# Rebalancing the start-up phase across the Scalar, Vector and Tensor engines: output-table turns, decay tables, projection order, and SiLU folded into the group-input copy

A Trainium2 kernel in raw Bass, reviewed for correctness before it was run.

## The reference

~~~python
import numpy as np
import jax
import jax.numpy as jnp
def _softmax(x, axis=-1):
    return jax.nn.softmax(x, axis=axis)
def _gelu(x):
    return jax.nn.gelu(x, approximate=True)
def _silu(x):
    return jax.nn.silu(x)
def _sigmoid(x):
    return jax.nn.sigmoid(x)
def _layernorm(x, axis=-1, eps=1e-05):
    m = jnp.mean(x, axis=axis, keepdims=True)
    v = jnp.var(x, axis=axis, keepdims=True)
    return (x - m) / jnp.sqrt(v + eps)
def _scatter_add(tgt, idx, src, axis=0):
    return tgt.at[idx].add(src)
def _segment_sum(src, seg, n):
    return jax.ops.segment_sum(src, seg, n)
kernel_name = 'mk_seq_postln_d1_jaxref_r8_41af75'
def setup_inputs(seed: int=0):
    np.random.seed(seed)
    _w = jnp.asarray
    def _L0_attn_setup():
        import jax, jax.numpy as jnp
        import numpy as np
        from jax import lax
        H = 256
        N = 8
        B, L, D_MODEL = (4, 512, 128)
        D_CONV = 4
        def _s4d_kernel(log_dt, log_A_real, A_imag, C_re, C_im, L):
            dt = jnp.exp(log_dt)
            A = -jnp.exp(log_A_real) + 1j * A_imag
            C = C_re + 1j * C_im
            dtA = dt[:, None] * A
            Ct = C * (jnp.exp(dtA) - 1.0) / A
            t = jnp.arange(L, dtype=jnp.float32)
            vand = jnp.exp(dtA[:, :, None] * t)
            return 2.0 * jnp.einsum('hn,hnl->hl', Ct, vand).real
        key = jax.random.key(seed)
        ks = jax.random.split(key, 10)
        hidden_states = jax.random.normal(ks[0], (B, L, D_MODEL), dtype=jnp.float32)
        W_in = jax.random.normal(ks[1], (2 * H, D_MODEL), dtype=jnp.float32) / np.sqrt(D_MODEL)
        conv_w = jax.random.normal(ks[2], (H, D_CONV), dtype=jnp.float32) / np.sqrt(D_CONV)
        conv_b = jax.random.normal(ks[3], (H,), dtype=jnp.float32) * 0.1
        u = jax.random.uniform(ks[4], (H,), dtype=jnp.float32)
        log_dt = jnp.log(0.001) + u * (jnp.log(0.1) - jnp.log(0.001))
        log_A_real = jnp.log(0.5 * jnp.ones((H, N), dtype=jnp.float32))
        A_imag = jnp.pi * jnp.broadcast_to(jnp.arange(N, dtype=jnp.float32), (H, N)).copy()
        C_re = jax.random.normal(ks[5], (H, N), dtype=jnp.float32)
        C_im = jax.random.normal(ks[6], (H, N), dtype=jnp.float32)
        D = jnp.ones((H,), dtype=jnp.float32)
        W_out = jax.random.normal(ks[7], (D_MODEL, H), dtype=jnp.float32) / np.sqrt(H)
        return dict(hidden_states=hidden_states, W_in=W_in, conv_w=conv_w, conv_b=conv_b, log_dt=log_dt, log_A_real=log_A_real, A_imag=A_imag, C_re=C_re, C_im=C_im, D=D, W_out=W_out)
    _L0_attn_in = _L0_attn_setup()
    def _L0_ffn_setup():
        import jax, jax.numpy as jnp
        import numpy as np
        D_MODEL = 128
        D_FF = 512
        NUM_EXPERTS = 8
        key = jax.random.key(seed)
        ks = jax.random.split(key, 8)
        scale_in = 1.0 / np.sqrt(D_MODEL)
        scale_ff = 1.0 / np.sqrt(D_FF)
        x = jax.random.normal(ks[0], (4, 256, D_MODEL), dtype=jnp.float32)
        gate_w = jax.random.uniform(ks[1], (NUM_EXPERTS, D_MODEL), jnp.float32, -scale_in, scale_in)
        gate_b = jax.random.uniform(ks[2], (NUM_EXPERTS,), jnp.float32, -scale_in, scale_in)
        expert_bias = jnp.zeros((NUM_EXPERTS,), dtype=jnp.float32)
        w1 = jax.random.uniform(ks[3], (NUM_EXPERTS, D_MODEL, D_FF), jnp.float32, -scale_in, scale_in)
        b1 = jax.random.uniform(ks[4], (NUM_EXPERTS, D_FF), jnp.float32, -scale_in, scale_in)
        w2 = jax.random.uniform(ks[5], (NUM_EXPERTS, D_FF, D_MODEL), jnp.float32, -scale_ff, scale_ff)
        b2 = jax.random.uniform(ks[6], (NUM_EXPERTS, D_MODEL), jnp.float32, -scale_ff, scale_ff)
        return {'x': x, 'gate_w': gate_w, 'gate_b': gate_b, 'expert_bias': expert_bias, 'w1': w1, 'b1': b1, 'w2': w2, 'b2': b2}
    _L0_ffn_in = _L0_ffn_setup()
    _d = {'L0_attn_hidden_states': _L0_attn_in['hidden_states'], 'L0_attn_W_in': _L0_attn_in['W_in'], 'L0_attn_conv_w': _L0_attn_in['conv_w'], 'L0_attn_conv_b': _L0_attn_in['conv_b'], 'L0_attn_log_dt': _L0_attn_in['log_dt'], 'L0_attn_log_A_real': _L0_attn_in['log_A_real'], 'L0_attn_A_imag': _L0_attn_in['A_imag'], 'L0_attn_C_re': _L0_attn_in['C_re'], 'L0_attn_C_im': _L0_attn_in['C_im'], 'L0_attn_D': _L0_attn_in['D'], 'L0_attn_W_out': _L0_attn_in['W_out'], 'L0_ffn_gate_w': _L0_ffn_in['gate_w'], 'L0_ffn_gate_b': _L0_ffn_in['gate_b'], 'L0_ffn_expert_bias': _L0_ffn_in['expert_bias'], 'L0_ffn_w1': _L0_ffn_in['w1'], 'L0_ffn_b1': _L0_ffn_in['b1'], 'L0_ffn_w2': _L0_ffn_in['w2'], 'L0_ffn_b2': _L0_ffn_in['b2']}
    _x0 = _d['L0_attn_hidden_states']
    _d['L0_attn_hidden_states'] = jax.random.normal(jax.random.fold_in(jax.random.key(seed), 1), (8, 512, 128), dtype=_x0.dtype)
    del _x0
    return _d
def reference(L0_attn_hidden_states, L0_attn_W_in, L0_attn_conv_w, L0_attn_conv_b, L0_attn_log_dt, L0_attn_log_A_real, L0_attn_A_imag, L0_attn_C_re, L0_attn_C_im, L0_attn_D, L0_attn_W_out, L0_ffn_gate_w, L0_ffn_gate_b, L0_ffn_expert_bias, L0_ffn_w1, L0_ffn_b1, L0_ffn_w2, L0_ffn_b2):
    def _L0_attn_ref(hidden_states, W_in, conv_w, conv_b, log_dt, log_A_real, A_imag, C_re, C_im, D, W_out):
        import jax, jax.numpy as jnp
        import numpy as np
        from jax import lax
        H = 256
        N = 8
        B, L, D_MODEL = (4, 512, 128)
        D_CONV = 4
        def _s4d_kernel(log_dt, log_A_real, A_imag, C_re, C_im, L):
            dt = jnp.exp(log_dt)
            A = -jnp.exp(log_A_real) + 1j * A_imag
            C = C_re + 1j * C_im
            dtA = dt[:, None] * A
            Ct = C * (jnp.exp(dtA) - 1.0) / A
            t = jnp.arange(L, dtype=jnp.float32)
            vand = jnp.exp(dtA[:, :, None] * t)
            return 2.0 * jnp.einsum('hn,hnl->hl', Ct, vand).real
        B, L, _ = hidden_states.shape
        xz = jnp.einsum('bld,ed->bel', hidden_states, W_in)
        x, z = jnp.split(xz, 2, axis=1)
        w = conv_w.shape[-1]
        xp = jnp.pad(x, ((0, 0), (0, 0), (w - 1, 0)))
        x = lax.conv_general_dilated(xp, conv_w[:, None, :], (1,), 'VALID', dimension_numbers=('NCH', 'OIH', 'NCH'), feature_group_count=x.shape[1])
        x = jax.nn.silu(x + conv_b[None, :, None])
        k = _s4d_kernel(log_dt, log_A_real, A_imag, C_re, C_im, L)
        n = 2 * L
        y = jnp.fft.irfft(jnp.fft.rfft(x, n=n) * jnp.fft.rfft(k, n=n), n=n)[..., :L]
        y = y + x * D[None, :, None]
        y = y * jax.nn.silu(z)
        return jnp.einsum('bhl,dh->bld', y, W_out)
    def _L0_ffn_ref(x, gate_w, gate_b, expert_bias, w1, b1, w2, b2):
        import jax, jax.numpy as jnp
        import numpy as np
        D_MODEL = 128
        D_FF = 512
        NUM_EXPERTS = 8
        gate_logits = jnp.einsum('bsd,ed->bse', x, gate_w) + gate_b + expert_bias
        top_idx = jnp.argmax(gate_logits, axis=-1)
        out = jnp.zeros_like(x)
        for e in range(NUM_EXPERTS):
            mask = (top_idx == e)[..., None].astype(x.dtype)
            h = jax.nn.relu(jnp.einsum('bsd,df->bsf', x, w1[e]) + b1[e])
            y = jnp.einsum('bsf,fd->bsd', h, w2[e]) + b2[e]
            out = out + mask * y
        return out
    x = L0_attn_hidden_states
    x = _layernorm(x + _L0_attn_ref(x, L0_attn_W_in, L0_attn_conv_w, L0_attn_conv_b, L0_attn_log_dt, L0_attn_log_A_real, L0_attn_A_imag, L0_attn_C_re, L0_attn_C_im, L0_attn_D, L0_attn_W_out), axis=-1)
    x = _layernorm(x + _L0_ffn_ref(x, L0_ffn_gate_w, L0_ffn_gate_b, L0_ffn_expert_bias, L0_ffn_w1, L0_ffn_b1, L0_ffn_w2, L0_ffn_b2), axis=-1)
    return x
_drawn_inputs = setup_inputs
def setup_inputs(seed=0):
    import zlib
    import numpy as np
    out = dict(_drawn_inputs(seed))
    spreads = {'L0_attn_log_A_real': (-0.6931471824645996, 0.2),
     'L0_attn_D': (1.0, 0.2),
     'L0_ffn_expert_bias': (0.0, 0.1)}
    factors = {'L0_ffn_b1': 2.802}
    for name, (base, spread) in spreads.items():
        noise = np.random.default_rng([zlib.crc32(name.encode()), seed]).standard_normal(out[name].shape)
        drawn = base * np.exp(spread * noise) if base else spread * noise
        out[name] = jnp.asarray(drawn.astype(out[name].dtype))
    for name, factor in factors.items():
        out[name] = (out[name] * factor).astype(out[name].dtype)
    return out
~~~

## The kernel before

This version passed the check below.

Parts that the change does not touch are left out, as marked.

~~~python
import math
from contextlib import ExitStack
import numpy as np
import concourse.bass as bass
from concourse import mybir
F32 = mybir.dt.float32
I32 = mybir.dt.int32
U32 = mybir.dt.uint32
ALU = mybir.AluOpType
ACT = mybir.ActivationFunctionType
AX = mybir.AxisListType
P = 128
BATCH, SEQ, DM = 8, 512, 128
CHAN, STATES, TAPS = 256, 8, 4
EXPERTS, DFF = 8, 512
TOKENS = BATCH * SEQ
CHUNK = P
CHUNKS = SEQ // CHUNK
TILES = TOKENS // P
PAIRS = TILES // 2
GH = 8
GROUPS = CHAN // GH
LAGS = CHUNKS - 1
SCOLS = LAGS * BATCH
KLEN = CHUNK + 1
KROW = 2 * CHUNK
BLOCKS = TILES + EXPERTS - 1
REGION = TOKENS + P
QUADS = TILES // 4
ROW = DM + 4
TOKEN_COL = DM
NO_TOKEN = 1 << 17
FCH = DFF // P
EPS = 1e-5
MAGIC = float(1.5 * 2 ** 23)
TWO_PI = 6.2831850
QUARTER = float(math.pi / 2)
TURN = float(1.0 / (2.0 * math.pi))
T_SLOTS = 8
LAG_ORDER = (3, 1, 2)
X_BANKS, Z_BANKS = (0, 1, 4, 5), (2, 3, 6, 7)
A_BATCH = 4
XPAD = TAPS - 1
EARLY = 14
ROWS_RING, OUT_RING, STAGE_RING, DEEP = 12, 8, 4, 4
# ... lines 46 to 53 left out
def build(nc, hidden_t, w_in_t, conv_w, conv_b, states, d_skip, w_out, gate_w_t,
          gate_b, expert_bias, w1, b1, w2, b2, out):
    kext = nc.dram_tensor("kernel_rows", [CHAN, KROW], F32).ap()
    rows_dram = nc.dram_tensor("decay_and_turns", [2, GH * STATES * GROUPS], F32).ap()
    toeplitz = bass.AP(kext.tensor, 0, [[1, P], [KROW, CHAN], [1, CHUNK]])
    spare = BLOCKS - TILES
    slots_dram = nc.dram_tensor("dispatched_rows", [EXPERTS * REGION + spare * P, ROW], F32).ap()
    out_rows = out.rearrange("b l d -> (b l) d")
    ctx = ExitStack()
    with ctx:
        def sb(name, shape, dt=F32):
            return ctx.enter_context(nc.sbuf_tensor(name, shape, dt))
        def sem(name):
            return ctx.enter_context(nc.semaphore(name))
        banks = ctx.enter_context(nc.psum_tensor("banks", [P, 8 * 512], F32))
        bank = [banks[:, i * 512:(i + 1) * 512] for i in range(8)]
        def backwards(i, at, count):
            return bass.AP(banks[:, :].tensor, i * 512 + at, [[8 * 512, P], [CHUNK, count], [-1, CHUNK]])
        X = sb("X", [P, CHAN, TILES])
        Z = sb("Z", [P, CHAN, TILES])
        BR = sb("BR", [P, 3 * 4096])
        CR = sb("CR", [P, GROUPS * KLEN])
        TR = sb("TR", [P, T_SLOTS * GH * CHUNK])
        RE = sb("RE", [P, 4096 + 3840])
        RW, EN = RE[:, 0:4096], RE[:, 4096:]
        Btab = BR[:, :].rearrange("p (m r n g) -> p m r n g", m=3, r=2, g=GROUPS)
        Ctab = CR[:, :].rearrange("p (g j) -> p g j", g=GROUPS)
        turnsC = BR[:, 0:GROUPS * KLEN].rearrange("p (g j) -> p g j", g=GROUPS)
        wholeC = BR[:, GROUPS * KLEN:2 * GROUPS * KLEN].rearrange("p (g j) -> p g j", g=GROUPS)
        Tring = TR[:, :].rearrange("p (s h u) -> p s h u", s=T_SLOTS, h=GH)
        Sel = TR[:, 0:1024].rearrange("p (g c) -> p g c", g=GROUPS)
        decay_row = RW[:, 0:2048]
        turns_row = RW[:, 2048:4096]
        decay = RE[:, 0:3 * 2048].rearrange("p (m c) -> p m c", m=LAGS)
        XT = sb("XT", [P, A_BATCH, XPAD + SEQ])
        Win = sb("Win", [P, 2 * CHAN])
        Wx = sb("Wx", [P, TAPS, CHAN])
        cbias = sb("cbias", [P, CHAN])
        BC = Wx[:, :, :].rearrange("p t c -> p (t c)").rearrange("p (k m c) -> p k m c", k=2, m=4)
        V = Win[:, 0:2 * GH * SCOLS].rearrange("p (k h c) -> p k h c", k=2, h=GH)
        cw_row = TR[0:1, 5120:5120 + TAPS * CHAN]
        one_row = TR[0:1, 6144:6144 + P]
        prm = EN[:, 2816:2976].rearrange("p (i g) -> p i g", i=5)
        sm = EN[:, 2048:2816].rearrange("p (i g) -> p i g", i=24)
        smt = EN[:, 3584:3584 + 2 * GROUPS].rearrange("p (i g) -> p i g", i=2)
        quarter = sb("quarter", [P, 1])
        tau = sb("tau", [P, LAGS])
        jrow = EN[:, 2976:2976 + KLEN]
        phase = sb("phase", [P, 1])
# ... lines 103 to 108 left out
        LATE = 2048 + 384
# ... lines 110 to 116 left out
        XG = EN[:, 2816:3328].rearrange("p (k h t) -> p k h t", k=2, h=GH)
        YT = EN[:, 3328:3840].rearrange("p (k c) -> p k c", k=2)
        GT = RW[:, 0:2048].rearrange("p (s k c) -> p s k c", s=2, k=4)
# ... lines 120 to 126 left out
        LG = EN[:, 3712:3744].rearrange("p (k e) -> p k e", k=4)
# ... lines 128 to 145 left out
        OH = EN[:, 0:64].rearrange("p (s k e) -> p s k e", s=2, e=EXPERTS)
# ... lines 147 to 152 left out
        XS = rows_home[:, 0:ROWS_RING * ROW].rearrange("p (s c) -> p s c", s=ROWS_RING)
        F = rows_home[:, 2048:2048 + OUT_RING * DM].rearrange("p (s c) -> p s c", s=OUT_RING)
        stage_home = Z[:, :, :].rearrange("p t c -> p (t c)")
        WS = stage_home[:, 0:STAGE_RING * DFF].rearrange("p (s c) -> p s c", s=STAGE_RING)
        HT = stage_home[:, 2048:2048 + DEEP * DFF].rearrange("p (s c) -> p s c", s=DEEP)
# ... lines 158 to 179 left out
        s_wx = sem("conv_weights_ready")
        s_const = sem("constants_ready")
        s_pstep = sem("pool_step")
        s_vstep = sem("vector_step")
        s_exp1 = sem("rates_ready")
        s_ang = sem("angles_ready")
        s_tanh = sem("tanh_ready")
        s_sin1 = sem("sines_ready")
        s_dec = sem("decay_rates_ready")
        s_rat = sem("ratio_ready")
        s_atan = sem("arctan_ready")
        s_hyp = sem("hypotenuse_ready")
        s_rows = sem("rows_written")
        s_rowl = sem("rows_broadcast")
        s_ce = sem("c_decay_ready")
        s_ct = sem("c_turns_ready")
        s_cs = sem("c_sines_ready")
        s_c = sem("c_table_ready")
        s_sel0 = sem("selectors_zeroed")
        s_sel = sem("selectors_ready")
        s_kp = sem("kernel_rows_summed")
        s_kx = sem("kernel_rows_ready")
        s_kd = sem("kernel_rows_stored")
        s_a = sem("projection_ready")
        s_xb = sem("x_biased")
        s_x = sem("x_ready")
        s_xg = sem("group_input_ready")
        s_tm = sem("toeplitz_multiplied")
        s_yt = sem("product_copied")
        s_cc = sem("output_table_ready")
        s_zs = sem("gates_ready")
        s_z = sem("z_ready")
        s_bt = sem("state_turns_ready")
        s_bw = sem("state_turns_step")
        s_bs = sem("state_sines_ready")
        s_be = sem("state_decay_ready")
        s_t = [sem(f"toeplitz_loaded{k}") for k in range(T_SLOTS)]
        s_bc = sem("group_tables_ready")
        s_s = sem("states_summed")
        s_v = sem("states_ready")
        s_y = sem("group_done")
# ... lines 221 to 259 left out
        LOG_DT, LOG_A, A_IM, C_RE, C_IM = range(5)
        (DT, EA, AR, AI, TURNS, TH, EM1, ER, CM1, WR, WI, T1, T2, PP, QQ, AXX, AYY, MX, RAT, PHI, AMP, DEN, T3,
         T4) = range(24)
        def block_of(step, behind):
            n = step - behind
            return n if 0 <= n < BLOCKS else None
        def table_values(engine, which, n, last):
            return nc.values_load_multi_w_load_instructions(
                which[0:1, n:n + 4], engines=[engine.engine], min_val=0, max_val=last)[1]
# ... lines 269 to 284 left out
        def _(sp):
# ... lines 286 to 294 left out
            sp.wait_ge(s_dec, 2)
            sp.dma_start(rows_dram[0, :].rearrange("(n g) -> n g", g=GROUPS), sm[0:64, AR, :]).then_inc(s_rows, 16)
            sp.dma_start(rows_dram[1, :].rearrange("(n g) -> n g", g=GROUPS), sm[0:64, TURNS, :]).then_inc(s_rows, 16)
            sp.wait_ge(s_rows, 32)
            sp.dma_start(decay_row, rows_dram[0:1, :].to_broadcast([P, 2048])).then_inc(s_rowl, 16)
            sp.dma_start(turns_row, rows_dram[1:2, :].to_broadcast([P, 2048])).then_inc(s_rowl, 16)
            for b in range(A_BATCH, BATCH):
                sp.wait_ge(s_a, (b - A_BATCH) * 2 + 2)
                load_batch(sp, b)
            sp.wait_ge(s_kx, 3)
            sp.dma_start(kext.rearrange("(j p) c -> p j c", p=P), Kx[:, :, :]).then_inc(s_kd, 16)
            sp.wait_ge(s_kd, 16)
            def load_toeplitz(r, k):
                group = r * T_SLOTS + k
                if not isinstance(r, int):
                    sp.wait_ge(s_tm, group - (T_SLOTS - 1))
                sp.dma_start(Tring[:, k, :, :], toeplitz[:, bass.ds(group * GH, GH), :]).then_inc(s_t[k], 16)
            for k in range(T_SLOTS):
                load_toeplitz(0, k)
            sp.wait_ge(s_xb, PAIRS)
            sp.dma_start(w_out_d, w_out).then_inc(s_wo, 16)
            with sp.Fori(1, GROUPS // T_SLOTS) as r:
# ... lines 317 to 336 left out
            for e in range(0, EXPERTS, 2):
                row = sp.value_load(tail[0:1, e:e + 1], min_val=0, max_val=EXPERTS * REGION - P)
                sp.dma_start(slots_dram[bass.ds(row, P), :], empty_row).then_inc(s_tails, 16)
            w1_rows = w1.rearrange("e d f -> (e d) f")
            last_row = EXPERTS * REGION + (spare - 1) * P
            def load_slots(n, row):
                slot, turn = n % ROWS_RING, n // ROWS_RING
                if turn:
                    old = n - ROWS_RING
                    sp.wait_ge(s_out[old % OUT_RING], (old // OUT_RING + 1) * 16)
                sp.dma_start(XS[:, slot, :], slots_dram[bass.ds(row, P), :]).then_inc(s_xs[slot], 16)
            def stage_weights(n, e):
                wait_past(sp, s_up, n - (STAGE_RING - 1))
                sp.dma_start(WS[:, n % STAGE_RING, :], w1_rows[bass.ds(e * P, P), :]).then_inc(s_ws[n % STAGE_RING], 16)
            sp.wait_ge(s_be2, 1)
            experts = table_values(sp, bexp, 0, EXPERTS - 1)
# ... lines 353 to 370 left out
        def _(pool):
# ... lines 372 to 383 left out
            pool.wait_ge(s_pstep, 3)
            nc.gpsimd.tensor_tensor(mask8[:, :], mask16[:, 0:GH], mask16[:, GH:2 * GH], ALU.add).then_inc(s_const, 1)
            nc.gpsimd.memset(Sel, 0.0).then_inc(s_sel0, 1)
            nc.gpsimd.memset(Kx[:, :, :], 0.0).then_inc(s_const, 1)
            nc.gpsimd.memset(ident[:, :], 1.0)
            nc.gpsimd.memset(epscol[:, :], EPS)
            nc.gpsimd.memset(quarter[:, :], QUARTER).then_inc(s_pstep, 1)
            pool.wait_ge(s_pstep, 4)
            nc.gpsimd.affine_select(out=ident[:, :], in_=ident[:, :], compare_op=ALU.is_equal, fill=0.0, base=0,
                                    pattern=[[-1, P]], channel_multiplier=1).then_inc(s_const, 1)
            def group_tables(r, k):
                g = r * 2 + k
# ... lines 396 to 398 left out
                nc.gpsimd.tensor_tensor(
                    BC[:, k, 0:LAGS, :].rearrange("p m (r n) -> p m r n", r=2),
                    Btab[:, :, :, :, one].rearrange("p m r n g -> p m r (n g)"),
                    falls.unsqueeze(2).to_broadcast([P, LAGS, 2, GH * STATES]), ALU.mult).then_inc(s_bc, 1)
            pool.wait_ge(s_c, 2)
            nc.gpsimd.memset(ones, 1.0)
# ... lines 405 to 407 left out
            nc.gpsimd.iota(brow, [[1, BLOCKS + 1]], base=0, channel_multiplier=0, allow_small_or_imprecise_dtypes=True)
            pool.wait_ge(s_a, PAIRS)
            nc.gpsimd.memset(before, 1.0).then_inc(s_cconst, 1)
            pool.wait_ge(s_cconst, 1)
            nc.gpsimd.affine_select(out=before, in_=before, compare_op=ALU.is_gt, fill=0.0, base=0, pattern=[[1, P]],
                                    channel_multiplier=-1).then_inc(s_cconst, 1)
            pool.wait_ge(s_bs, LAGS * 2)
            pool.wait_ge(s_be, LAGS)
            for k in range(2):
                group_tables(0, k)
# ... lines 418 to 447 left out
        def _(act):
# ... lines 449 to 452 left out
            nc.scalar.activation(sm[:, DT, :], prm[:, LOG_DT, :], ACT.Exp)
            nc.scalar.activation(sm[:, EA, :], prm[:, LOG_A, :], ACT.Exp).then_inc(s_exp1, 1)
            act.wait_ge(s_dec, 1)
            nc.scalar.activation(sm[:, TH, :], sm[:, AR, :], ACT.Tanh, scale=0.5).then_inc(s_tanh, 1)
            act.wait_ge(s_ang, 1)
            nc.scalar.activation(smt[:, :, :], smt[:, :, :], ACT.Sin, scale=TWO_PI).then_inc(s_sin1, 1)
            def c_decay(groups):
                for g in groups:
                    last = nc.scalar.activation(Ctab[:, g, :], jrow[:, :], ACT.Exp, scale=sm[:, AR, g:g + 1])
                last.then_inc(s_ce, 1)
            act.wait_ge(s_pad, 2)
            c_decay(range(EARLY))
            act.wait_ge(s_rat, 1)
            nc.scalar.activation(sm[:, PHI, :], sm[:, RAT, :], ACT.Arctan).then_inc(s_atan, 1)
            nc.scalar.activation(sm[:, T4, :], sm[:, T3, :], ACT.Sqrt).then_inc(s_hyp, 1)
            def keep_z(i, k):
                n = i * 4 + k
                act.wait_ge(s_a, n + 1)
                nc.scalar.activation(z_pairs[:, :, k % 2, :, bass.ds(i * 2 + k // 2, 1)].rearrange("p c j b -> p j (c b)"),
                                     bank[Z_BANKS[k]][:, :].rearrange("p (j c) -> p j c", j=2), ACT.Copy).then_inc(s_z, 1)
            def state_sines(i):
                for q, scale, bias in ((1, TWO_PI, 0.0), (0, -TWO_PI, quarter[:, :])):
                    rows = Btab[:, LAG_ORDER[i] - 1, q, :, :].rearrange("p n g -> p (n g)")
                    act.wait_ge(s_bt, i * 2 + 2)
                    nc.scalar.activation(rows, rows, ACT.Sin, scale=scale, bias=bias).then_inc(s_bs, 1)
            def state_decay(lag):
                nc.scalar.activation(decay[:, lag, :], decay_row, ACT.Exp, scale=tau[:, lag:lag + 1]).then_inc(s_be, 1)
            def c_sines(half):
                part = turnsC[:, half * 16:half * 16 + 16, :].rearrange("p g j -> p (g j)")
                act.wait_ge(s_ct, half + 1)
                nc.scalar.activation(part, part, ACT.Sin, scale=TWO_PI).then_inc(s_cs, 1)
            keep_z(0, 0)
            c_decay(range(EARLY, GROUPS))
            for k in range(1, 4):
                keep_z(0, k)
            c_sines(0)
            keep_z(1, 0)
            c_sines(1)
            keep_z(1, 1)
            keep_z(1, 2)
            act.wait_ge(s_const, 3)
            act.wait_ge(s_rowl, 32)
            state_sines(0)
            keep_z(1, 3)
            keep_z(2, 0)
            state_sines(1)
            keep_z(2, 1)
            keep_z(2, 2)
            keep_z(2, 3)
            keep_z(3, 0)
            state_sines(2)
            for lag in (2, 1, 0):
                state_decay(lag)
            def silu_x(r, rows):
                part = X[:, r * T_SLOTS * GH:(r + 1) * T_SLOTS * GH, :].rearrange("p c (q b) -> p (c q) b", b=BATCH)[:, :, rows]
                nc.scalar.activation(part, part, ACT.Silu).then_inc(s_x, 1)
            act.wait_ge(s_xb, PAIRS - 4)
            for r in range(GROUPS // T_SLOTS):
                silu_x(r, slice(0, BATCH - 2))
            for k in range(1, 4):
                keep_z(3, k)
            act.wait_ge(s_xb, PAIRS)
            silu_x(0, slice(BATCH - 2, BATCH))
            def group_input(r, k):
                g = r * 2 + k
                wait_past(act, s_tm, g - 1)
                nc.scalar.activation(XG[:, k, :, :], X[:, bass.ds(g * GH, GH), :], ACT.Copy).then_inc(s_xg, 1)
            def group_product(r, k):
                g = r * 2 + k
                wait_past(act, s_y, g - 1)
                nc.scalar.activation(BC[:, k, LAGS, :], Ctab[:, bass.ds(g, 1), 1:KLEN].rearrange("p g j -> p (g j)"),
                                     ACT.Copy).then_inc(s_cc, 1)
                act.wait_ge(s_tm, g + 1)
                later_first = backwards(k, CHUNK - 1, 2)
                nc.scalar.activation(YT[:, k, :].rearrange("p (j u) -> p j u", j=2), later_first, ACT.Copy).then_inc(s_yt, 1)
            act.wait_ge(s_x, GROUPS // T_SLOTS + 1)
            for k in range(2):
                group_input(0, k)
            for r in range(1, GROUPS // T_SLOTS):
                silu_x(r, slice(BATCH - 2, BATCH))
            act.wait_ge(s_x, 2 * (GROUPS // T_SLOTS))
            act.wait_ge(s_z, PAIRS)
            def gate_silu(r):
                part = Z[:, bass.ds(r * 2 * GH, 2 * GH), :].rearrange("p c t -> p (c t)")
                nc.scalar.activation(part, part, ACT.Silu).then_inc(s_zs, 1)
            def groups_and_gate(r):
                for k in range(2):
                    group_product(r, k)
                    group_input(r + 1, k)
                gate_silu(r + 1)
            gate_silu(0)
            groups_and_gate(0)
            with act.Fori(1, GROUPS // 2 - 1) as r:
                groups_and_gate(r)
            for k in range(2):
                group_product(GROUPS // 2 - 1, k)
            def copy_gated(s):
                at = quad_of(s, 0)
                if at:
                    n, slot, batch = at
                    wait_past(act, s_o, n * 4 - 4)
                    for j in range(2):
                        act.wait_ge(s_tp, n * 4 + (j * 2 + 2))
                        nc.scalar.activation(GT[:, slot, j * 2:j * 2 + 2, :].rearrange("p k c -> p (k c)"), bank[j],
                                             ACT.Copy).then_inc(s_gt, 1)
            def squares(s):
                at = quad_of(s, 1)
# ... lines 560 to 582 left out
            for e in range(1, EXPERTS, 2):
                row = act.value_load(tail[0:1, e:e + 1], min_val=0, max_val=EXPERTS * REGION - P)
                act.dma_start(slots_dram[bass.ds(row, P), :], empty_row).then_inc(s_tails, 16)
            def copy_slots(step):
                n = block_of(step, 0)
                if n is not None:
                    act.wait_ge(s_ep, n + 1)
                    wait_past(act, s_up, n - (DEEP - 1))
                    nc.scalar.activation(XsT[:, n % DEEP, :], bank[4 + n % 2][:, 0:P], ACT.Copy).then_inc(s_ext, 1)
            def expert_deviation(step):
                n = block_of(step, 3)
# ... lines 594 to 598 left out
            def bias_and_relu(step, experts):
                n = block_of(step, 1)
                if n is not None:
# ... lines 602 to 604 left out
                    for c in range(FCH):
                        last = nc.scalar.activation(HT[:, slot, c * P:c * P + P], bank[n % 4][:, c * P:c * P + P], ACT.Relu,
                                                    bias=B1[:, bass.ds(experts[n % 4] * FCH + c, 1)])
                    last.then_inc(s_ht, 1)
            act.wait_ge(s_b1, 16)
            act.wait_ge(s_be2, 1)
# ... lines 611 to 618 left out
        def _(dve):
            steps = [0]
            def done(instruction):
                steps[0] += 1
                instruction.then_inc(s_vstep, 1)
                dve.wait_ge(s_vstep, steps[0])
            tt = nc.vector.tensor_tensor
            ts = nc.vector.tensor_scalar
# ... lines 627 to 634 left out
            done(stt(v(AI), v(DT), TURN, prm[:, A_IM, :], ALU.mult, ALU.mult))
            nc.vector.tensor_copy(v(TURNS), v(AI)).then_inc(s_dec, 2)
            done(ts(smt[:, 1, :], v(AI), 0.5, None, ALU.mult))
            done(nc.vector.tensor_copy(smt[:, 0, :], v(AI)))
            done(ts(sm[:, T1:T1 + 2, :], smt[:, :, :], MAGIC, MAGIC, ALU.add, ALU.subtract))
            tt(smt[:, :, :], smt[:, :, :], sm[:, T1:T1 + 2, :], ALU.subtract).then_inc(s_ang, 1)
            dve.wait_ge(s_win, 16)
            dve.wait_ge(s_cwb, 2)
            for j in range(2):
                tt(Wx[:, j * 2:j * 2 + 2, :], Win[:, 0:CHAN].unsqueeze(1).to_broadcast([P, 2, CHAN]),
                   bank[6 + j][:, :].rearrange("p (t c) -> p t c", t=2), ALU.mult).then_inc(s_wx, 1)
            def bias(i, k):
                n = i * 4 + k
                dve.wait_ge(s_a, n + 1)
                b = bass.ds(i * 2 + k // 2, 1)
                tt(x_pairs[:, :, k % 2, :, b].rearrange("p c j b -> p j (c b)"),
                   bank[X_BANKS[k]][:, :].rearrange("p (j c) -> p j c", j=2),
                   cbias[:, :].unsqueeze(1).to_broadcast([P, 2, CHAN]), ALU.add).then_inc(s_xb, 1)
            def state_turns(i, step):
                lag = tau[:, LAG_ORDER[i] - 1:LAG_ORDER[i]]
                for half in range(2):
# ... lines 656 to 658 left out
                    if step:
                        dve.wait_ge(s_bw, i * 6 + ((step - 1) * 2 + half + 1))
                    if step == 0:
                        ts(cosine, row, lag, MAGIC, ALU.mult, ALU.add).then_inc(s_bw, 1)
                    elif step == 1:
                        ts(cosine, cosine, MAGIC, None, ALU.subtract).then_inc(s_bw, 1)
                    elif step == 2:
                        stt(sine, row, lag, cosine, ALU.mult, ALU.subtract).then_inc(s_bw, 1)
                    else:
                        stt(cosine, sine, -1.0, sine, ALU.mult, ALU.max).then_inc(s_bt, 1)
# ... lines 669 to 699 left out
            done(tt(v(T1), v(RAT), v(RAT), ALU.mult))
            ts(v(T3), v(T1), 1.0, None, ALU.add).then_inc(s_rat, 1)
            dve.wait_ge(s_rat, 1)
            done(tt(v(T1), v(EA), v(EA), ALU.mult))
# ... lines 704 to 706 left out
            done(stt(v(DEN), v(DEN), 2.0, v(MX), ALU.mult, ALU.mult))
            bias(0, 0)
            dve.wait_ge(s_atan, 1)
            done(ts(v(PHI), v(PHI), TURN, None, ALU.mult))
            def reflect(condition, about):
                done(ts(v(T2), v(PHI), -2.0, about, ALU.mult, ALU.add))
                done(tt(v(T2), v(T2), v(T1), ALU.mult))
                done(tt(v(PHI), v(PHI), v(T2), ALU.add))
            done(tt(v(T1), v(AYY), v(AXX), ALU.is_gt))
            reflect(T1, 0.25)
            done(ts(v(T1), v(PP), 0.0, None, ALU.is_lt))
            reflect(T1, 0.5)
            done(ts(v(T1), v(QQ), 0.0, None, ALU.is_lt))
            reflect(T1, 0.0)
            dve.wait_ge(s_const, 1)
            done(ts(v(PHI), v(PHI), phase[:, :], None, ALU.add))
            dve.wait_ge(s_hyp, 1)
            done(tt(v(AMP), v(T4), v(DEN), ALU.mult))
            dve.wait_ge(s_sel0, 1)
            at = bass.AP(TR[:, :].tensor, 0, [[T_SLOTS * GH * CHUNK, P], [4 * 32, GROUPS // 4], [32 + GH, 4], [1, GH]])
            tt(at, v(AMP).rearrange("p (a b) -> p a b", b=4).unsqueeze(3).to_broadcast([P, GROUPS // 4, 4, GH]),
               mask16[:, 0:GH].unsqueeze(1).unsqueeze(1).to_broadcast([P, GROUPS // 4, 4, GH]), ALU.mult).then_inc(s_sel, 1)
            def c_turns(half):
                for g in range(half * 16, half * 16 + 16):
                    last = ts(turnsC[:, g, :], jrow[:, :], sm[:, TURNS, g:g + 1], sm[:, PHI, g:g + 1], ALU.mult, ALU.add)
                done(last)
                part, whole = turnsC[:, half * 16:half * 16 + 16, :], wholeC[:, half * 16:half * 16 + 16, :]
                done(ts(whole, part, MAGIC, MAGIC, ALU.add, ALU.subtract))
                tt(part, part, whole, ALU.subtract).then_inc(s_ct, 1)
            def c_table(half):
                part = slice(half * 16, half * 16 + 16)
                dve.wait_ge(s_ce, 2)
                dve.wait_ge(s_cs, half + 1)
                tt(Ctab[:, part, :], Ctab[:, part, :], turnsC[:, part, :], ALU.mult).then_inc(s_c, 1)
            c_turns(0)
            bias(0, 1)
            bias(0, 2)
            c_turns(1)
            bias(0, 3)
            dve.wait_ge(s_ct, 2)
            dve.wait_ge(s_rowl, 32)
            state_turns(0, 0)
            state_turns(0, 1)
            c_table(0)
            bias(1, 0)
            state_turns(0, 2)
            c_table(1)
            bias(1, 1)
            state_turns(0, 3)
            bias(1, 2)
            dve.wait_ge(s_c, 2)
            state_turns(1, 0)
            state_turns(1, 1)
            bias(1, 3)
            state_turns(1, 2)
            bias(2, 0)
            state_turns(1, 3)
            bias(2, 1)
            dve.wait_ge(s_const, 2)
            dve.wait_ge(s_late, 64)
            dve.wait_ge(s_kp, 1)
            for j in range(2):
                nc.vector.tensor_copy(Kx[:, j:j + 1, 0:CHUNK], backwards(4 + j, CHUNK - 1, 1))\
                  .then_inc(s_kx, 1)
            dve.wait_ge(s_kx, 2)
            tt(Kx[:, :, CHUNK - 1], Kx[:, :, CHUNK - 1], dskip[:, :], ALU.add).then_inc(s_kx, 1)
            state_turns(2, 0)
            state_turns(2, 1)
            bias(2, 2)
            state_turns(2, 2)
            bias(2, 3)
            state_turns(2, 3)
            for k in range(4):
                bias(3, k)
            def states(r, k):
                g = r * 2 + k
                dve.wait_ge(s_s, g + 1)
                wait_past(dve, s_y, g - 1)
                stt(V[:, k, :, :], bank[6 + k][:, 0:GH * SCOLS].rearrange("p (h c) -> p h c", h=GH),
                    sm[:, AMP, bass.ds(g, 1)], mask8[:, :].unsqueeze(2).to_broadcast([P, GH, SCOLS]), ALU.mult, ALU.mult)\
                    .then_inc(s_v, 1)
            def output(r, k):
                g = r * 2 + k
                group = X[:, bass.ds(g * GH, GH), :].rearrange("p h t -> p (h t)")
                gates = Z[:, bass.ds(g * GH, GH), :].rearrange("p h t -> p (h t)")
                dve.wait_ge(s_zs, r + 1)
                dve.wait_ge(s_y, g + 1)
                tt(group, bank[4 + k][:, 0:GH * TILES], gates, ALU.mult).then_inc(s_yc, 1)
            dve.wait_ge(s_a, PAIRS)
            dve.wait_ge(s_const, 3)
            dve.wait_ge(s_late, 64)
            ts(centre[:, 0:DM], ident[:, :], 1.0 / DM, None, ALU.subtract).then_inc(s_ctr, 1)
            tt(gbias[:, 2, :], gbias[:, 0, :], gbias[:, 1, :], ALU.add).then_inc(s_ctr, 1)
            states(0, 0)
# ... lines 801 to 811 left out
            nc.vector.tensor_copy(Wo.rearrange("p j c -> p (j c)"), bank[3][:, 0:2 * (DM + EXPERTS)])\
              .then_inc(s_wox, 1)
            def scale(s):
                at = quad_of(s, 1)
                if at:
# ... lines 817 to 920 left out
            for step in range(2, BLOCKS + 3):
# ... lines 922 to 929 left out
                    normalize(old)
                if new is not None:
                    moments(new)
                    if new % 4 == 3 and new + 1 < BLOCKS:
                        experts = table_values(dve, bexp, new + 1, EXPERTS - 1)
        @block.tensor
        def _(pe):
            mm = nc.tensor.matmul
            def project(i, k):
                n = i * 4 + k
                batch = i * 2 + k // 2
                slot = batch % A_BATCH
                pe.wait_ge(s_xt[slot], (batch // A_BATCH + 1) * 16)
                wait_past(pe, s_xb, n - 3)
                wait_past(pe, s_z, n - 3)
                if k >= 2 and i == 2:
                    pe.wait_ge(s_kx, 2)
                for j in range(2):
                    chunk = k % 2 * 2 + j
                    for tap in range(TAPS):
                        at = chunk * CHUNK + tap
                        mm(bank[X_BANKS[k]][:, j * CHAN:(j + 1) * CHAN], XT[:, slot, at:at + CHUNK], Wx[:, tap, :],
                           start=(tap == 0), stop=(tap == TAPS - 1))
                    at = XPAD + chunk * CHUNK
                    last = mm(bank[Z_BANKS[k]][:, j * CHAN:(j + 1) * CHAN], XT[:, slot, at:at + CHUNK], Win[:, CHAN:],
                              start=True, stop=True)
                last.then_inc(s_a, 1)
            pe.wait_ge(s_one, 1)
            pe.wait_ge(s_cw, 16)
            for j in range(2):
                mm(bank[6 + j][:, :], one_row[:, :], cw_row[:, j * 512:j * 512 + 512], start=True, stop=True).then_inc(s_cwb, 1)
            pe.wait_ge(s_wx, 2)
            pe.wait_ge(s_pad, 1)
            steps = [(i, k) for i in range(4) for k in range(4)]
            for i, k in steps[:10]:
                project(i, k)
            pe.wait_ge(s_xb, 8)
            pe.wait_ge(s_sel, 1)
            pe.wait_ge(s_c, 2)
            for q in range(4):
                for strip in range(4):
                    for half in range(2):
                        g = half * 16 + strip * 4 + q
                        last = mm(bank[4 + half][strip * 32:strip * 32 + 32, 0:CHUNK], Sel[:, g, :], Ctab[:, g, 0:CHUNK],
                                  start=(q == 0), stop=(q == 3))
            last.then_inc(s_kp, 1)
            for i, k in steps[10:]:
                project(i, k)
            def mix(r, k):
                g = r * T_SLOTS + k
                s, yt = bank[6 + k % 2], bank[k % 2]
                xg = XG[:, k % 2, :, :]
                out_s = s[:, 0:GH * SCOLS].rearrange("p (h c) -> p h c", h=GH)
                pe.wait_ge(s_xg, g + 1)
                pe.wait_ge(s_bc, g + 1)
                wait_past(pe, s_v, g - 1)
                for lag in range(LAGS):
                    cols = SCOLS - lag * BATCH
                    last = mm(out_s[:, :, lag * BATCH:], BC[:, k % 2, lag, :], xg[:, :, 0:cols], start=(lag == 0),
                              stop=(lag == LAGS - 1))
                last.then_inc(s_s, 1)
                pe.wait_ge(s_t[k], (r + 1) * 16)
                wait_past(pe, s_yt, g - 1)
                for h in range(GH):
                    at, part = h // 4 * P, h % 4 * TILES
                    last = mm(yt[part:part + TILES, at:at + P], xg[:, h, :], Tring[:, k, h, :], start=True, stop=True)
                last.then_inc(s_tm, 1)
            def finish(r, k):
                g, slot = r * T_SLOTS + k, k % 2
# ... lines 999 to 1006 left out
                mm(y[:, 0:GH * TILES].rearrange("p (h t) -> p h t", h=GH)[:, :, BATCH:], BC[:, slot, LAGS, :],
                   V[:, slot, :, :], start=False, stop=True).then_inc(s_y, 1)
            pe.wait_ge(s_z, PAIRS)
            pe.wait_ge(s_kx, 2)
            pe.wait_ge(s_const, 3)
            mix(0, 0)
            for k in range(1, T_SLOTS):
# ... lines 1014 to 1025 left out
            for j in range(2):
                last = mm(bank[3][:, j * (DM + EXPERTS):(j + 1) * (DM + EXPERTS)], w_out_d[:, j * P:j * P + P], centre[:, :],
                          start=True, stop=True)
            last.then_inc(s_wop, 1)
            pe.wait_ge(s_yc, GROUPS)
            def transpose_gated(s):
                at = quad_of(s, 0)
                if at:
                    n, slot, batch = at
                    for k in range(4):
                        wait_past(pe, s_gt, n * 2 + (k // 2 - 1))
                        for j in range(2):
                            at = (k % 2) * 256 + j * P
                            last = nc.tensor.transpose(bank[k // 2][:, at:at + P], X[:, j * P:j * P + P, batch + k * BATCH],
                                                       ident[:, :])
                        last.then_inc(s_tp, 1)
            def output_projection(s):
                at = quad_of(s, 1)
                if at:
# ... lines 1045 to 1049 left out
                    for k in range(4):
# ... lines 1051 to 1053 left out
                        for j in range(2):
                            last = mm(projected(slot, k), GT[:, slot, k, j * P:j * P + P], Wo[:, j, :], start=False,
                                      stop=(j == 1))
                        last.then_inc(s_o, 1)
            def count(s):
                at = quad_of(s, 2)
# ... lines 1060 to 1083 left out
            def up(step):
                n = block_of(step, 1)
                if n is not None:
# ... lines 1087 to 1090 left out
                    for c in range(FCH):
                        last = mm(bank[n % 4][:, c * P:c * P + P], WS[:, stage, c * P:c * P + P], XsT[:, n % DEEP, :],
                                  start=True, stop=True)
                    last.then_inc(s_up, 1)
            def down(step, experts):
                n = block_of(step, 2)
                if n is not None:
# ... lines 1098 to 1100 left out
                    for c in range(FCH):
                        last = mm(bank[6 + n % 2][:, 0:P], HT[:, n % DEEP, c * P:c * P + P],
                                  W2[:, e, c * DM:(c + 1) * DM].rearrange("p e d -> p (e d)"),
                                  start=(c == 0), stop=(c == FCH - 1))
                    last.then_inc(s_dn, 1)
            experts = ()
            for step in range(BLOCKS + 2):
# ... lines 1108 to 1112 left out
_ORDER = ("hidden_t", "w_in_t", "conv_w", "conv_b", "states", "d_skip",
          "w_out", "gate_w_t", "gate_b", "expert_bias", "w1", "b1", "w2", "b2")
def kernel(**inputs):
# ... lines 1116 to 1147 left out
    for name in _ORDER:
        x = _np.ascontiguousarray(laid[name])
        arrays[name] = x
        args.append(nc.dram_tensor(name, x.shape, _mybir.dt.from_np(x.dtype), kind="ExternalInput").ap())
    args.append(nc.dram_tensor("out", (BATCH, SEQ, DM), F32, kind="ExternalOutput").ap())
# ... lines 1153 to 1156 left out
~~~

## The change

The change shortens the serial start-up before the grouped convolution loop. The Scalar engine now forms the output-table angles (`jrow * TURNS + PHI`) with `ACT.Identity` and computes one decay table early. The Vector engine keeps only the range reduction and starts the first state turns sooner, which a smaller `wholeC` allows. The kernel-row matmuls move from after ten projections to after thirteen. The separate in-place SiLU passes over X are dropped because `group_input` applies `ACT.Silu` while copying into XG.

~~~diff
--- before.py
+++ after.py
@@ -78,9 +78,9 @@
         RW, EN = RE[:, 0:4096], RE[:, 4096:]
         Btab = BR[:, :].rearrange("p (m r n g) -> p m r n g", m=3, r=2, g=GROUPS)
         Ctab = CR[:, :].rearrange("p (g j) -> p g j", g=GROUPS)
         turnsC = BR[:, 0:GROUPS * KLEN].rearrange("p (g j) -> p g j", g=GROUPS)
-        wholeC = BR[:, GROUPS * KLEN:2 * GROUPS * KLEN].rearrange("p (g j) -> p g j", g=GROUPS)
+        wholeC = BR[:, GROUPS * KLEN:GROUPS * KLEN + 16 * KLEN].rearrange("p (g j) -> p g j", g=16)
         Tring = TR[:, :].rearrange("p (s h u) -> p s h u", s=T_SLOTS, h=GH)
         Sel = TR[:, 0:1024].rearrange("p (g c) -> p g c", g=GROUPS)
         decay_row = RW[:, 0:2048]
         turns_row = RW[:, 2048:4096]
@@ -191,8 +191,10 @@
         s_hyp = sem("hypotenuse_ready")
         s_rows = sem("rows_written")
         s_rowl = sem("rows_broadcast")
         s_ce = sem("c_decay_ready")
+        s_cl = sem("c_turns_laid_out")
+        s_phi = sem("c_phase_ready")
         s_ct = sem("c_turns_ready")
         s_cs = sem("c_sines_ready")
         s_c = sem("c_table_ready")
         s_sel0 = sem("selectors_zeroed")
@@ -201,9 +203,8 @@
         s_kx = sem("kernel_rows_ready")
         s_kd = sem("kernel_rows_stored")
         s_a = sem("projection_ready")
         s_xb = sem("x_biased")
-        s_x = sem("x_ready")
         s_xg = sem("group_input_ready")
         s_tm = sem("toeplitz_multiplied")
         s_yt = sem("product_copied")
         s_cc = sem("output_table_ready")
@@ -480,58 +481,59 @@
             def c_sines(half):
                 part = turnsC[:, half * 16:half * 16 + 16, :].rearrange("p g j -> p (g j)")
                 act.wait_ge(s_ct, half + 1)
                 nc.scalar.activation(part, part, ACT.Sin, scale=TWO_PI).then_inc(s_cs, 1)
+            def c_turns(half):
+                act.wait_ge(s_phi, 1)
+                for g in range(half * 16, half * 16 + 16):
+                    last = nc.scalar.activation(turnsC[:, g, :], jrow[:, :], ACT.Identity, scale=sm[:, TURNS, g:g + 1],
+                                                bias=sm[:, PHI, g:g + 1])
+                last.then_inc(s_cl, 1)
             keep_z(0, 0)
+            act.wait_ge(s_rowl, 32)
+            state_decay(2)
+            c_turns(0)
+            keep_z(0, 1)
+            c_turns(1)
+            keep_z(0, 2)
+            keep_z(0, 3)
             c_decay(range(EARLY, GROUPS))
-            for k in range(1, 4):
-                keep_z(0, k)
+            keep_z(1, 0)
+            act.wait_ge(s_const, 3)
             c_sines(0)
-            keep_z(1, 0)
+            keep_z(1, 1)
             c_sines(1)
-            keep_z(1, 1)
             keep_z(1, 2)
-            act.wait_ge(s_const, 3)
-            act.wait_ge(s_rowl, 32)
             state_sines(0)
             keep_z(1, 3)
             keep_z(2, 0)
+            keep_z(2, 1)
             state_sines(1)
-            keep_z(2, 1)
             keep_z(2, 2)
             keep_z(2, 3)
             keep_z(3, 0)
             state_sines(2)
-            for lag in (2, 1, 0):
+            keep_z(3, 1)
+            act.wait_ge(s_bw, LAGS * 6)
+            for lag in (1, 0):
                 state_decay(lag)
-            def silu_x(r, rows):
-                part = X[:, r * T_SLOTS * GH:(r + 1) * T_SLOTS * GH, :].rearrange("p c (q b) -> p (c q) b", b=BATCH)[:, :, rows]
-                nc.scalar.activation(part, part, ACT.Silu).then_inc(s_x, 1)
-            act.wait_ge(s_xb, PAIRS - 4)
-            for r in range(GROUPS // T_SLOTS):
-                silu_x(r, slice(0, BATCH - 2))
-            for k in range(1, 4):
+            for k in range(2, 4):
                 keep_z(3, k)
-            act.wait_ge(s_xb, PAIRS)
-            silu_x(0, slice(BATCH - 2, BATCH))
             def group_input(r, k):
                 g = r * 2 + k
                 wait_past(act, s_tm, g - 1)
-                nc.scalar.activation(XG[:, k, :, :], X[:, bass.ds(g * GH, GH), :], ACT.Copy).then_inc(s_xg, 1)
+                nc.scalar.activation(XG[:, k, :, :], X[:, bass.ds(g * GH, GH), :], ACT.Silu).then_inc(s_xg, 1)
             def group_product(r, k):
                 g = r * 2 + k
                 wait_past(act, s_y, g - 1)
                 nc.scalar.activation(BC[:, k, LAGS, :], Ctab[:, bass.ds(g, 1), 1:KLEN].rearrange("p g j -> p (g j)"),
                                      ACT.Copy).then_inc(s_cc, 1)
                 act.wait_ge(s_tm, g + 1)
                 later_first = backwards(k, CHUNK - 1, 2)
                 nc.scalar.activation(YT[:, k, :].rearrange("p (j u) -> p j u", j=2), later_first, ACT.Copy).then_inc(s_yt, 1)
-            act.wait_ge(s_x, GROUPS // T_SLOTS + 1)
+            act.wait_ge(s_xb, PAIRS)
             for k in range(2):
                 group_input(0, k)
-            for r in range(1, GROUPS // T_SLOTS):
-                silu_x(r, slice(BATCH - 2, BATCH))
-            act.wait_ge(s_x, 2 * (GROUPS // T_SLOTS))
             act.wait_ge(s_z, PAIRS)
             def gate_silu(r):
                 part = Z[:, bass.ds(r * 2 * GH, 2 * GH), :].rearrange("p c t -> p (c t)")
                 nc.scalar.activation(part, part, ACT.Silu).then_inc(s_zs, 1)
@@ -718,66 +720,64 @@
             reflect(T1, 0.5)
             done(ts(v(T1), v(QQ), 0.0, None, ALU.is_lt))
             reflect(T1, 0.0)
             dve.wait_ge(s_const, 1)
-            done(ts(v(PHI), v(PHI), phase[:, :], None, ALU.add))
+            ts(v(PHI), v(PHI), phase[:, :], None, ALU.add).then_inc(s_phi, 1)
             dve.wait_ge(s_hyp, 1)
             done(tt(v(AMP), v(T4), v(DEN), ALU.mult))
             dve.wait_ge(s_sel0, 1)
             at = bass.AP(TR[:, :].tensor, 0, [[T_SLOTS * GH * CHUNK, P], [4 * 32, GROUPS // 4], [32 + GH, 4], [1, GH]])
             tt(at, v(AMP).rearrange("p (a b) -> p a b", b=4).unsqueeze(3).to_broadcast([P, GROUPS // 4, 4, GH]),
                mask16[:, 0:GH].unsqueeze(1).unsqueeze(1).to_broadcast([P, GROUPS // 4, 4, GH]), ALU.mult).then_inc(s_sel, 1)
-            def c_turns(half):
-                for g in range(half * 16, half * 16 + 16):
-                    last = ts(turnsC[:, g, :], jrow[:, :], sm[:, TURNS, g:g + 1], sm[:, PHI, g:g + 1], ALU.mult, ALU.add)
-                done(last)
-                part, whole = turnsC[:, half * 16:half * 16 + 16, :], wholeC[:, half * 16:half * 16 + 16, :]
+            def c_fraction(half):
+                dve.wait_ge(s_cl, half + 1)
+                part, whole = turnsC[:, half * 16:half * 16 + 16, :], wholeC
                 done(ts(whole, part, MAGIC, MAGIC, ALU.add, ALU.subtract))
                 tt(part, part, whole, ALU.subtract).then_inc(s_ct, 1)
             def c_table(half):
                 part = slice(half * 16, half * 16 + 16)
                 dve.wait_ge(s_ce, 2)
                 dve.wait_ge(s_cs, half + 1)
                 tt(Ctab[:, part, :], Ctab[:, part, :], turnsC[:, part, :], ALU.mult).then_inc(s_c, 1)
-            c_turns(0)
-            bias(0, 1)
-            bias(0, 2)
-            c_turns(1)
-            bias(0, 3)
-            dve.wait_ge(s_ct, 2)
             dve.wait_ge(s_rowl, 32)
             state_turns(0, 0)
             state_turns(0, 1)
+            bias(0, 1)
+            bias(0, 2)
+            state_turns(0, 2)
+            c_fraction(0)
+            bias(0, 3)
+            bias(1, 0)
+            state_turns(0, 3)
+            c_fraction(1)
+            bias(1, 1)
+            bias(1, 2)
             c_table(0)
-            bias(1, 0)
-            state_turns(0, 2)
+            bias(1, 3)
             c_table(1)
-            bias(1, 1)
-            state_turns(0, 3)
-            bias(1, 2)
             dve.wait_ge(s_c, 2)
             state_turns(1, 0)
             state_turns(1, 1)
-            bias(1, 3)
+            bias(2, 0)
             state_turns(1, 2)
-            bias(2, 0)
+            bias(2, 1)
             state_turns(1, 3)
-            bias(2, 1)
+            bias(2, 2)
+            state_turns(2, 0)
+            state_turns(2, 1)
+            bias(2, 3)
+            state_turns(2, 2)
+            state_turns(2, 3)
+            bias(3, 0)
             dve.wait_ge(s_const, 2)
             dve.wait_ge(s_late, 64)
             dve.wait_ge(s_kp, 1)
             for j in range(2):
                 nc.vector.tensor_copy(Kx[:, j:j + 1, 0:CHUNK], backwards(4 + j, CHUNK - 1, 1))\
                   .then_inc(s_kx, 1)
             dve.wait_ge(s_kx, 2)
             tt(Kx[:, :, CHUNK - 1], Kx[:, :, CHUNK - 1], dskip[:, :], ALU.add).then_inc(s_kx, 1)
-            state_turns(2, 0)
-            state_turns(2, 1)
-            bias(2, 2)
-            state_turns(2, 2)
-            bias(2, 3)
-            state_turns(2, 3)
-            for k in range(4):
+            for k in range(1, 4):
                 bias(3, k)
             def states(r, k):
                 g = r * 2 + k
                 dve.wait_ge(s_s, g + 1)
@@ -941,10 +941,10 @@
                 slot = batch % A_BATCH
                 pe.wait_ge(s_xt[slot], (batch // A_BATCH + 1) * 16)
                 wait_past(pe, s_xb, n - 3)
                 wait_past(pe, s_z, n - 3)
-                if k >= 2 and i == 2:
-                    pe.wait_ge(s_kx, 2)
+                if i == 3 and k >= 2:
+                    pe.wait_ge(s_kx, k - 1)
                 for j in range(2):
                     chunk = k % 2 * 2 + j
                     for tap in range(TAPS):
                         at = chunk * CHUNK + tap
@@ -960,11 +960,11 @@
                 mm(bank[6 + j][:, :], one_row[:, :], cw_row[:, j * 512:j * 512 + 512], start=True, stop=True).then_inc(s_cwb, 1)
             pe.wait_ge(s_wx, 2)
             pe.wait_ge(s_pad, 1)
             steps = [(i, k) for i in range(4) for k in range(4)]
-            for i, k in steps[:10]:
+            for i, k in steps[:13]:
                 project(i, k)
-            pe.wait_ge(s_xb, 8)
+            pe.wait_ge(s_xb, 12)
             pe.wait_ge(s_sel, 1)
             pe.wait_ge(s_c, 2)
             for q in range(4):
                 for strip in range(4):
@@ -972,9 +972,9 @@
                         g = half * 16 + strip * 4 + q
                         last = mm(bank[4 + half][strip * 32:strip * 32 + 32, 0:CHUNK], Sel[:, g, :], Ctab[:, g, 0:CHUNK],
                                   start=(q == 0), stop=(q == 3))
             last.then_inc(s_kp, 1)
-            for i, k in steps[10:]:
+            for i, k in steps[13:]:
                 project(i, k)
             def mix(r, k):
                 g = r * T_SLOTS + k
                 s, yt = bank[6 + k % 2], bank[k % 2]
~~~

## The check

The check is the build for the chip, then a run in the instruction-level simulator with its race detector on. The run must end, and the outputs must be finite and agree with the reference within bounds. The ways it can end:

A. it passes
B. a data race: two accesses to the same memory (SBUF, PSUM or DRAM) that nothing orders, a PSUM bank conflict among them
C. a semaphore race: a wait that different increments can meet, or an increment or clear that is not ordered with a wait and can change what the wait sees
D. deadlock or hang: instructions wait on each other for ever, whether the build finds the cycle, the simulator stops, or the run times out
E. NaN or inf turns up in an output or on the way
F. wrong values: finite, but they differ from the reference by more than the check allows
G. a read of memory that was never written or still holds another tile's data, or an access out of bounds
H. the build refuses the kernel: no space, an operand or instruction that the hardware rules do not allow, or a check of the builder such as low-precision accumulation
I. the chip stops the program with an error

## The review, before the run

**Aliasing in BR.** `turnsC` is columns 0–4127. `wholeC` shrinks from 4128–8255 to 4128–6191. `LAG_ORDER[0]` is 3, so `state_turns(0, *)` writes 8192–12287, now disjoint from both; dropping the `s_ct` wait is sound. The second and third lags write 0–4095 and 4096–8191. Both still come after `dve.wait_ge(s_c, 2)`.

**`wholeC` reused by both halves.** The second `ts(whole, ...)` overwrites what the first half's `tt(part, part, whole, ...)` read, with only Vector program order between them. The first `ts` is covered by `done`, so just a same-engine write after read remains. The passing version already relies on that order on the Scalar engine: `state_decay(1)` reads `decay_row` and `state_decay(0)` overwrites it with no wait between. Safe.

**Decay tables in RE.** `decay[2]` is EN 0–2047, below `sm`, `prm` and `jrow`. `decay[1]` overwrites `turns_row`. `act.wait_ge(s_bw, LAGS * 6)` asks for 18, and steps 0–2 give 6 increments for each of 3 lags, so every read of `turns_row` is finished. `decay[0]` comes last, and Pool waits for all three.

**Angle handoff.** `s_phi` (1) orders PHI and the earlier TURNS. `s_cl` reaches 2 and Vector waits for 1 and 2. `s_ct`, `s_cs` and `s_c` then chain as before. PHI has no later Vector reader, so losing its `done` is harmless. Anything behind `s_c >= 2` still follows the last PHI read, now through `s_cl`. `jrow` was ordered by `s_pad >= 2`.

**PSUM.** Projections n = 10 and 11 fill banks 4 and 5; `pe.wait_ge(s_xb, 12)` means both are drained before the kernel rows use them. Projection 12 uses banks 0 and 2. Projection 14 reuses bank 4 after `s_kx >= 1`, and 15 reuses bank 5 after `s_kx >= 2`; `k - 1` gives exactly those values. The `Kx` copies wait for `s_kp`.

**Deadlock.** Reading `wait_past(..., n - 3)` as a four-deep ring:
- Projection 5 needs `keep_z(0, 1)`, after `c_turns(0)`, which needs only `s_phi`.
- Projection 7 needs `bias(0, 3)`, after `c_fraction(0)`, which needs `s_cl` 1.
- Projection 9 needs `bias(1, 1)` (`s_cl` 2) and `keep_z(1, 1)` (`s_ct` 1).
- Projection 11 needs `bias(1, 3)` (`s_ce` 2, `s_cs` 1) and `keep_z(1, 3)` (`s_bt` 2).
- Projection 12 needs `bias(2, 0)`, after both `c_table` calls.
- The kernel rows need `bias(2, 3)`, hence projection 11, already issued.
- `bias(3, 0)` needs projection 12, issued before the kernel rows.
- `keep_z(3, 1)` needs projection 13, which waits on nothing later.

No cycle appears.

**SiLU move.** X is read through `group_input`, now after `act.wait_ge(s_xb, PAIRS)` (16 increments). The D skip sits in `Kx`, so the visible code never needs activated X elsewhere. `output` overwrites a group only after `s_y`. The XG waits are unchanged. No visible use of the removed `s_x` remains.

**Numerics.** Scalar computes the affine as one fused step (the Trainium skill, "ScalarE: Activation LUTs"). The argument stays within tens of turns and the same MAGIC reduction bounds the sine. Shapes match: `[P, 16, 129]` on both sides.

**Least trusted place.** `state_decay(2)` reads `tau[:, 2:3]` before `act.wait_ge(s_const, 3)`, which used to precede every `state_decay`. If Pool writes `tau` no later than the instruction carrying the second `s_pad` increment, `act.wait_ge(s_pad, 2)` covers it. If `tau` comes after that, neither `s_rowl` nor `s_a` visibly orders it, and the detector would report a race. The Pool lines are not shown. `tau` is a small start-up constant probably set beside `jrow`, so coverage is somewhat more likely than not.

Chances: A 62%, B 25%, C 1%, D 3%, E 1%, F 3%, G 2%, H 3%, I 0%.

Forecast: A.

## The result

The version failed with a data race.

~~~text
RaceCondition: Single-core race (core 0)
WRITE(BR) without proper synchronization with prior op READ(BR) which is DVE instruction #73, but this WRITE is only synchronized with DVE instructions through #72.
Prior Instruction I-4380 : DVE TensorTensor wait:S[vector_step]>=55 out=[dt.float32@BR_set:[[12288, 128], [1, 2064]]] in=[dt.float32@BR_set:[[12288, 128], [1, 2064]], dt.float32@BR_set+4128:[[12288, 128], [1, 2064]]] op=AluOpType.subtract  update:S[c_turns_ready]++1
Current Instruction I-4390 : DVE TensorScalarPtr wait:S[c_turns_laid_out]>=2 out=[dt.float32@BR_set+4128:[[12288, 128], [1, 2064]]] in=[dt.float32@BR_set+2064:[[12288, 128], [1, 2064]], 12582912, 12582912] op0=AluOpType.add reverse0=False op1=AluOpType.subtract reverse1=False apply_transpose=False is_tensor_scalar_addr=False is_scalar_tensor_tensor=False is_tensor_tensor_scan=False negate_second_output=False  update:S[vector_step]++1
~~~

## The repair

A later version passed the same check. Against the failing version:

~~~diff
--- before.py
+++ after.py
@@ -724,18 +724,19 @@
             ts(v(PHI), v(PHI), phase[:, :], None, ALU.add).then_inc(s_phi, 1)
             dve.wait_ge(s_hyp, 1)
             done(tt(v(AMP), v(T4), v(DEN), ALU.mult))
             dve.wait_ge(s_sel0, 1)
             at = bass.AP(TR[:, :].tensor, 0, [[T_SLOTS * GH * CHUNK, P], [4 * 32, GROUPS // 4], [32 + GH, 4], [1, GH]])
             tt(at, v(AMP).rearrange("p (a b) -> p a b", b=4).unsqueeze(3).to_broadcast([P, GROUPS // 4, 4, GH]),
                mask16[:, 0:GH].unsqueeze(1).unsqueeze(1).to_broadcast([P, GROUPS // 4, 4, GH]), ALU.mult).then_inc(s_sel, 1)
             def c_fraction(half):
                 dve.wait_ge(s_cl, half + 1)
+                wait_past(dve, s_ct, half)
                 part, whole = turnsC[:, half * 16:half * 16 + 16, :], wholeC
                 done(ts(whole, part, MAGIC, MAGIC, ALU.add, ALU.subtract))
                 tt(part, part, whole, ALU.subtract).then_inc(s_ct, 1)
             def c_table(half):
                 part = slice(half * 16, half * 16 + 16)
                 dve.wait_ge(s_ce, 2)
                 dve.wait_ge(s_cs, half + 1)
                 tt(Ctab[:, part, :], Ctab[:, part, :], turnsC[:, part, :], ALU.mult).then_inc(s_c, 1)
             dve.wait_ge(s_rowl, 32)
~~~

## Why

**The fault.** The change makes both halves of the range reduction share one scratch area, and no wait separates the two uses.

Before, `c_turns` took `wholeC[:, half * 16:half * 16 + 16, :]`. With `KLEN` = 129, the first half used BR columns 4128–6191 and the second used 6192–8255. The new line is `wholeC = BR[:, GROUPS * KLEN:GROUPS * KLEN + 16 * KLEN]`, and `c_fraction` uses all of it for each half. Both halves therefore write and read 4128–6191. This matches `BR_set+4128` with 2064 columns in both instructions of the message.

`c_fraction(half)` issues two Vector instructions:
- `done(ts(whole, part, ...))` writes the scratch, raises `s_vstep`, and the engine waits for it.
- `tt(part, part, whole, ALU.subtract).then_inc(s_ct, 1)` reads the scratch. It raises `s_ct`, and Vector does not wait for that.

The prior instruction is half 0's `tt`: it writes BR from column 0 and reads column 4128. The current one is half 1's `ts`: it reads column 2064 (16 × 129), writes column 4128, and carries the wait `s_cl >= 2`.

Between them Vector runs `bias(0, 3)`, `bias(1, 0)` and `state_turns(0, 3)`. Their waits are:
- `s_a >= 4` and `s_a >= 5`. Projections 3 and 4 wait on inputs, `s_xb` and `s_z`, not on `s_ct`.
- `s_bw >= 5` and `s_bw >= 6`. Both values come from `state_turns(0, 2)`, which precedes `c_fraction(0)`.
- `s_cl >= 2`. This comes from the Scalar engine's `c_turns(1)`, which waits on `s_phi` and comes before `c_sines(0)`, the first Scalar wait on `s_ct`.

None of these shows that half 0's `tt` has finished. The last Vector completion known is that of half 0's `ts`, through the `vector_step>=55` printed on the prior instruction. That fits "only synchronized with DVE instructions through #72", with the `tt` as #73.

The old code needed no wait here because the two scratch slices were disjoint. It also happened to have one: `done(last)` in `c_turns(1)` waited for a Vector instruction issued after half 0's `tt` and before half 1's `ts` on `whole`, which by the detector's way of counting ("through #72") should have covered the `tt`. Moving the angles to the Scalar engine took that wait away. The shrink does serve the reordering: the old area ran to column 8255, and `state_turns(0, *)` writes from 8192. The saved space was paid for with a new write-after-read dependence.

**The repair.** One line is added: `wait_past(dve, s_ct, half)`. The body of `wait_past` is left out above. From its uses it appears to skip values that are not positive. For half 1 it waits for `s_ct` to reach 1, and half 0's `tt` is the only source of that first increment. The overwrite then starts only after the read has completed, so the line orders the two accesses rather than hiding them from the detector. It adds no cycle, because an earlier instruction of the same engine meets the wait.

Every other line of the change stayed and the later version passed. The early `state_decay(2)`, the projection order, the `s_kx` waits and the SiLU move have no part in the failure. The move of the angles to Scalar matters in that `done(last)` left the Vector stream with it.

**Not settled.** The Scalar pair `state_decay(1)` then `state_decay(0)` also has a write after a read with no wait between, and it passed before the change and after the repair. That pair is on another engine, and its writer also reads the same columns. Which difference lets it through is not shown.

## On a chip

Harm on a chip is not shown and looks unlikely: four Vector instructions (two `bias`, two in `state_turns(0, 3)`) lie between the read and the overwrite. The Trainium skill page "VectorE: DVE Perf Modes" says the drain does not make a same-engine read-after-write safe, but that one intervening Vector instruction removed the stale read it measured. It gives no measurement for a write after a read, so this rests on analogy.

## The review in hindsight

The review found the exact place and then closed it wrongly: "just a same-engine write after read remains. The passing version already relies on that order on the Scalar engine ... Safe." The `state_decay` pair is real and had passed, but it is on another engine and its writer works in place. Whether the check accepts a plain write after read on Vector was assumed.

Listing Vector's waits after half 0's `tt` would have kept the suspicion open: `s_a` 4 and 5, `s_bw` 5 and 6, `s_cl` 2. None depends on that `tt`, and its only signal, `s_ct`, is not waited for on Vector before the next write of `whole`. The old code was a hint as well: it gave each half its own columns and had `done(last)` between the two passes, so the passing version never tested this order.

B received 25%, but for `tau`. That suspicion did not come true, since `state_decay(2)` is unchanged in the version that passed. The traces of PSUM, deadlock and the rest of the handoffs agree with the repair needing no other line.

## What to carry to other kernels

When a change shrinks a scratch buffer so that two passes share columns that used to be disjoint, look for a wait that proves the first pass's last read has finished before the second pass writes. Program order on one engine did not satisfy the race detector here, even with other instructions between the two. List the waits between the two accesses and trace each back to its increment. One passing pair on another engine does not clear a new pair.
